# A change to a kernel

A Trainium2 kernel in raw Bass. Each change is traced through the code before it is run; then its result is given, and at the end why.

## The inputs

The reference program's inputs, by name, type and shape:

~~~text
x: float32 [4, 512, 512]
ctx_1024: float32 [4, 512, 256]
L0_attn_weight_qkv: float32 [768, 512]
L0_attn_weight_proj: float32 [512, 512]
L0_xattn_in_proj_w: float32 [512, 256]
L0_xattn_conv_w: float32 [512, 4]
L0_xattn_conv_b: float32 [512]
L0_xattn_x_proj_w: float32 [48, 512]
L0_xattn_dt_proj_w: float32 [512, 16]
L0_xattn_dt_proj_b: float32 [512]
L0_xattn_A_log: float32 [512, 16]
L0_xattn_D: float32 [512]
L0_ffn_lut: float32 [16]
L0_ffn_gate_idx: int32 [1376, 512]
L0_ffn_up_idx: int32 [1376, 512]
L0_ffn_down_idx: int32 [512, 1376]
~~~

## The kernel

This version passes the check below. Parts that the changes do not touch are left out, as marked.

~~~python
import concourse.bass as bass
from concourse import mybir
from contextlib import ExitStack
S, L, H = 4, 512, 512
QT, HD = 4, 32
DM, DI, DS, DR, TAPS = 256, 512, 16, 16, 4
P = 128
LQ = L // S
ET = DI // P
HT = H // P
CR = 4
DR_RING = 8
# ... lines 13 to 20 left out
def decoder_kernel(nc, xT, x, ctxT, wqkvT, wpT, ipT, chan, xpT, dtT, lut, idx, ident_c, headsum_c, spread_c,
# ... lines 22 to 32 left out
    with top:
# ... lines 34 to 43 left out
        layer(nc, top, ident, banks, (stats, meanvar, vareps, rstd, shift, minus_half), xT, x, ctxT, wqkvT, wpT,
              ipT, chan, xpT, dtT, ident_c, x1_scratch, y_scratch, y2_scratch, c_scratch, lut, idx, x2_scratch,
              wd_scratch, w0_scratch, out)
def layer(nc, top, ident, banks, ln, xT, x, ctxT, wqkvT, wpT, ipT, chan, xpT, dtT, ident_c, x1_scratch,
          y_scratch, y2_scratch, c_scratch, lut, idx, x2_scratch, wd_scratch, w0_scratch, out):
# ... lines 49 to 94 left out
    with ffn_buffers as ctx:
        def sb(name, shape, dt=f32):
            return ctx.enter_context(nc.sbuf_tensor(name, shape, dt))
        table = sb("table", [P, 16])
        table_gap = sb("table_gap", [P, 8])
# ... lines 100 to 120 left out
        (ip_in, ch_in, ident_in, wqkv_in, wp_in, w_in, ctx_in, xT_in, x_in, negA_ready, setup_done, mask_ready, half_ready,
# ... lines 122 to 126 left out
         rstd_ready, mean_rstd_ready, shift_ready, x1_ready, c_stored, x1_out, y_out, ysum_out) = [sem(n) for n in (
# ... lines 128 to 132 left out
             "rstd_ready mean_rstd_ready shift_ready x1_ready c_stored x1_out y_out ysum_out").split()]
# ... lines 134 to 137 left out
        G0 = DS * S - DS // 2
        N_W = 3
        OWN_FROM = 3
        WARM = 4
        DOWN = (3, 2, 1)
        N_ROW = len(DOWN)
        nth = lambda s: S - 1 - s
        PV = [(i, j) for i in DOWN for j in range(i + 1)]
        N_PV = len(PV)
        pv_done = lambda i: sum(k + 1 for k in DOWN if k >= i)
        DT_JOBS = lambda m: [(kind, m, e + d) for e in (0, 2) for kind in ("dt", "expneg") for d in (0, 1)]
        RAMP_JOBS = ([("in", 0, et) for et in range(ET)] + [("kv", 0, s) for s in range(S - 1)] + [("xp", 0, 0)] + DT_JOBS(0)
                     + [("bt", 0, 0), ("kv", 0, 3), ("q", 0, 3)] + [("uT", 0, lc) for lc in range(S)]
                     + [("dT", 0, lc) for lc in range(S)] + [("q", 0, 2), ("q", 0, 1)])
        NEXT_AT = {(0, 0): ("in", 0), (0, 1): ("in", 1), (0, 2): ("in", 2), (0, 3): ("in", 3),
                   (4, 2): ("kv", 0), (4, 3): ("kv", 1), (6, 0): ("kv", 2), (6, 1): ("kv", 3),
                   (7, 1): ("uT", 2), (7, 2): ("uT", 3), (8, 0): ("dt", 0), (8, 1): ("dt", 1),
                   (10, 0): ("dt", 2), (10, 1): ("dt", 3), (12, 0): ("q", 3), (12, 1): ("q", 2), (12, 2): ("q", 1),
                   (12, 3): ("dT", 0), (13, 0): ("dT", 1), (13, 1): ("dT", 2), (13, 2): ("dT", 3)}
        ALSO_AT = {(4, 1): ("xp", 0), (6, 1): ("bt", 0), (7, 0): ("uT", 0)}
# ... lines 158 to 167 stand in the diff
            if (n, et) in att_at:
                out.append(("att", b, att_at[n, et]))
            if b + 1 < S:
                for table in (ALSO_AT, NEXT_AT, THEN_AT):
                    if (n, et) in table:
                        kind, i = table[n, et]
                        out.append((kind, b + 1, i))
                        if kind == "dt" and i % 2:
                            out += [("expneg", b + 1, i - 1), ("expneg", b + 1, i)]
            proj_at = PROJ_AT if b + 1 < S else LAST_PROJ_AT
            if (n, et) in proj_at:
                out.append(("proj", b, proj_at[n, et]))
            return out
        ORDERED = RAMP_JOBS + [job for b in range(S) for n in range(DS) for et in range(ET) for job in jobs_of(b, n, et)]
        N_RAMP = len(RAMP_JOBS)
        BANK = [at % 8 if at < N_RAMP else NB + at % (8 - NB) for at in range(len(ORDERED))]
        bank_of = lambda job: BANK[ORDERED.index(job)]
        def group_sum(g):
            if g >= G0:
                return ysum_out, ET * (g - G0) + ET
# ... lines 188 to 205 left out
        def bank_freed(job):
            at = ORDERED.index(job)
            before = [ORDERED[i] for i in range(at) if BANK[i] == BANK[at]]
# ... lines 209 to 236 left out
        first_table, first_gap, first_wait = flat_decay[:, 0:16], flat_decay[:, 16:24], flat_decay[:, 24:40]
        first_bit = lambda k: first_words.bitcast(u8).rearrange("p (n four) -> p n four", four=4)[:, :, k]
        FIRST_MUX = [(0, 1, 1), (2, 3, 1), (0, 2, 2), (4, 5, 1), (6, 7, 1), (4, 6, 2), (0, 4, 3)]
        first_idx_in, first_lut_in, first_gap_step, first_bits_step, first_leaf_ready, first_mux_ready, first_stored, first_in = [
            sem(n) for n in ("first_idx_in first_lut_in first_gap_step first_bits_step first_leaf_ready "
# ... lines 242 to 248 left out
        (gate_ready, gated, yT_out, x1y_ready, stat2_ready, mv2_ready, ve2_ready, rstd2_ready,
         shift2_ready, x2_ready, x2T_out, x2hi_ready, x2lo_ready, lut_in, gap_ready, bits_ready,
         spread_ready, diff_ready, leaf_ready, leaf7_ready, mux_ready, whi_ready, wlo_ready, wd_stored, gate_up_out, silu_ready,
         h_ready, wdhi_ready, wdlo_ready, hghi_ready, hglo_ready, group_step, hhi_ready, hlo_ready, down_out, x2_in,
         res4_ready, stat4_ready, mv4_ready, ve4_ready, rstd4_ready, shift4_ready, out_ready, stored) = [
             sem(n) for n in (
                 "gate_ready gated yT_out x1y_ready stat2_ready mv2_ready ve2_ready rstd2_ready "
                 "shift2_ready x2_ready x2T_out x2hi_ready x2lo_ready lut_in gap_ready bits_ready "
                 "spread_ready diff_ready leaf_ready leaf7_ready mux_ready whi_ready wlo_ready wd_stored gate_up_out silu_ready "
# ... lines 258 to 305 left out
        with nc.Block() as block:
            @block.sync
            def _(sp):
# ... lines 309 to 320 left out
                def load_x(c):
# ... lines 322 to 324 left out
                    elif c:
# ... lines 326 to 330 left out
                def repeat_c(g):
# ... lines 332 to 338 left out
                    sp.dma_start(crep[:, g % CR, :], c_scratch[m, n:n + 1, :].to_broadcast([P, L]))\
# ... lines 340 to 348 left out
                    sp.wait_ge(hc_ready, UN * m + 2 * ET)
                    sp.dma_start(y2_rows[:, m], group(DS * m + 1)).then_inc(odd_first, 16)
                def load_idx(kind, f):
                    first = 0 if kind == "gate_up" else 2 * H
                    par = side(kind, f)
                    sp.dma_start(idx_sb[:, par, 0:wide(kind)], idx[f, :, first:first + wide(kind)])\
                        .then_inc(idx_in[par], 16)
                def chunk_done(kind, f):
                    sp.wait_ge(mux_ready, nth_chunk(kind, f) * 7 + 7)
                def store_x2(b):
                    sp.wait_ge(x2_ready, b * 4 + 4)
                    sp.dma_start(x2_scratch[b].rearrange("(t p) h -> p t h", p=P), x1b[b]).then_inc(x2_out[b], 16)
                def store_wd(f):
                    chunk_done("down", f)
                    sp.dma_start(wd_scratch[f], w_down[:]).then_inc(wd_stored, 16)
                def load_row(b):
                    sp.wait_ge(*group_sum(DS * b + DS - 2))
# ... lines 366 to 371 stand in the diff
                sp.dma_start(first_words, idx[0, :, 0:2 * H]).then_inc(first_idx_in, 16)
                sp.dma_start(wqkv[:], wqkvT.rearrange("(t p) n -> p t n", p=P)).then_inc(wqkv_in, 16)
                load_ctx(1)
                sp.dma_start(wp[:], wpT.rearrange("(t p) n -> p t n", p=P)).then_inc(wp_in, 16)
                load_x(0)
                store_c(0)
                for g in range(CR - 1):
                    repeat_c(g)
                store_skip(0)
                for b in range(S):
                    for n in range(DS):
                        g = DS * b + n + CR - 1
                        if n == 0 and b == 0:
                            load_xT(1)
                        if n == 3 and b:
                            store_x1(b - 1)
                        if n == 2 and b + 2 < S:
                            load_ctx(b + 2)
                        if n == 5 and 0 < b < S - 1:
                            load_x(b)
                        if n == 13 and b == S - 2:
                            load_x(b + 1)
                        if n == 6 and b + 1 < S:
                            store_c(b + 1)
                        if n == 13 and b + 2 < S:
                            load_xT(b + 2)
                        if n == 13 and b + 1 < S:
                            store_skip(b + 1)
                        if g < DS * S:
                            repeat_c(g)
                        if n == 0 and b == 0:
                            sp.wait_ge(first_mux_ready, 7)
                            sp.dma_start(w0_scratch, first_leaf(0)).then_inc(first_stored, 16)
                        if n == 2:
                            store_first_odd(b)
# ... lines 407 to 415 stand in the diff
                sp.wait_ge(decay_ready, UNITS)
# ... lines 417 to 422 stand in the diff
                load_idx("down", 0)
                store_x2(0)
                store_x2(1)
                store_x2(2)
                store_x2(3)
                chunk_done(*SECOND)
                load_idx("gate_up", 2)
                with sp.Fori(0, LAST - 2) as f:
                    chunk_done("down", f)
                    load_idx("down", f + 1)
                    store_wd(f)
                    chunk_done("gate_up", f + 2)
                    load_idx("gate_up", f + 3)
                chunk_done("down", LAST - 2)
                load_idx("down", LAST - 1)
                store_wd(LAST - 2)
                chunk_done("gate_up", LAST)
# ... lines 440 to 463 left out
            def _(pe):
# ... lines 465 to 534 left out
                def do_job(job):
# ... lines 536 to 543 left out
                    elif kind == "kv":
                        project_kv(m, i, bank)
                    elif kind == "q":
                        project_q(m, i, bank)
                    elif kind == "xp":
                        x_proj(m, bank)
                    elif kind == "bt":
                        b_transposed(m, bank)
                    elif kind == "dt":
                        delta_mm(m, i, bank)
                    elif kind == "uT":
                        u_transposed(m, i, bank)
                    elif kind == "dT":
                        delta_transposed(m, i, bank)
                    elif kind == "att":
# ... lines 559 to 570 left out
                def state_summed(g, et):
                    if g == G0 and et == 0:
# ... lines 573 to 578 left out
                    mm(banks[:, NB + et, :], ident[:], state[:, g % GR, et, :], start=g == G0, stop=False)\
                        .then_inc(ysum_out, 1)
                def rest_summed():
                    pe.wait_ge(y_in[S - 1], 16)
                    for et in range(ET):
                        mm(banks[:, NB + et, :], ident[:], y_last[:, et, :], start=False, stop=True)\
                            .then_inc(ysum_out, 1)
# ... lines 586 to 592 left out
                for k in range(UNITS):
# ... lines 594 to 596 left out
                    if k // ET - 3 >= G0:
# ... lines 598 to 601 left out
                def y_over(k):
# ... lines 603 to 605 left out
                    elif k == S:
# ... lines 607 to 615 left out
                def x2_over(k):
                    b, lts = HALVES[k]
                    pe.wait_ge(x2_ready, 2 * k + 2)
                    if k % S:
                        pe.wait_ge(x2lo_ready, 2 * k)
                    for ht in range(HT):
                        for i, lt in enumerate(lts):
                            at = ht % 2 * 2 + i
                            last = nc.tensor.transpose(banks[:, x2T_bank(k, ht // 2), at * P:(at + 1) * P],
                                                       x1b[b][:, lt, ht * P:(ht + 1) * P], ident[:])
                        if ht % 2:
                            last.then_inc(x2T_out, 1)
                def gate_up(f, par, blocks=range(TB), first=False, halves=range(2)):
                    pe.wait_ge(wlo_ready, f + 1)
                    for tb in blocks:
                        if first:
                            pe.wait_ge(x2lo_ready, 4 + 4 * tb)
                            pe.wait_ge(x1y_ready, 8 + tb // 2 * 8)
                        else:
                            pe.wait_ge(h_ready, f * 4 - 3 + tb)
                        for w in halves:
                            for t in range(HT):
                                for n, (ws, xs) in enumerate(((0, 0), (0, 1), (1, 0))):
                                    last = mm(banks[:, 2 * tb + w, :], wgu[par][:, w, ws, t * P:(t + 1) * P],
                                              x2T[:, tb, xs, t, :],
                                              start=t == 0 and n == 0, stop=t == HT - 1 and n == 2)
                        if 1 in halves:
                            last.then_inc(gate_up_out, 1)
                y_over(0)
                rest_summed()
                y_over(1)
# ... lines 647 to 655 stand in the diff
                    gate_up(f + 1, 0)
                def down(bank, f, hi, lo):
                    rows = P if f < FT - 1 else FLAST
                    for n, (h, w) in enumerate(((hi, wd[0]), (hi, wd[1]), (lo, wd[0]))):
                        last = mm(banks[:, bank, :], h[0:rows], w[0:rows, f, :],
                                  start=f == 0 and n == 0, stop=f == FT - 1 and n == 2)
                    return last
                pe.wait_ge(h_ready, FT * 4)
                for f in range(FT):
                    pe.wait_ge(wdlo_ready, f + 1)
                    pe.wait_ge(hglo_ready, f + 1)
                    for t in range(GT):
                        last = down(t, f, *[hg[f % 2][s][:, t * P:(t + 1) * P] for s in range(2)])
                        if f == FT - 1:
                            last.then_inc(down_out, 1)
                    if f < FT - 1:
                        last.then_inc(group_step, 1)
                def four_tiles(t0, first=False):
                    for d in range(4):
                        pe.wait_ge(hlo_ready, t0 + d - GT + 1)
                        if not first:
                            pe.wait_ge(res4_ready, t0 + d - 3)
                        for f in range(FT):
                            last = down(4 + d, f, h_hi[d % 2][:, f, :], h_lo[d % 2][:, f, :])
                        last.then_inc(down_out, 1)
                four_tiles(GT, first=True)
                with pe.Fori(2 * GT, TT - 3, 4) as t0:
                    four_tiles(t0)
            @block.scalar
            def _(act):
                A = nc.scalar.activation
                act.dma_start(ch[:], chan).then_inc(ch_in, 16)
                act.dma_start(ident[:], ident_c).then_inc(ident_in, 16)
                act.dma_start(xp_w[:], xpT.rearrange("(t p) n -> p t n", p=P)).then_inc(w_in, 16)
# ... lines 690 to 696 stand in the diff
                    if et == 0 and m:
                        act.wait_ge(u_ready, ET * m)
                        act.wait_ge(delta_ready, ET * m)
                    act.wait_ge(inproj_out, ET * m + et + 1)
                    A(conv_in[:, et, :], banks[:, bank_of(("in", m, et)), :], ACT.Identity, bias=conv_b(et),
                      scale=conv_w(et, TAPS - 1)).then_inc(xp_ready, 1)
                def silu_u(m):
                    if m:
                        act.wait_ge(y_init, 16 * m)
                    for et in range(ET):
                        act.wait_ge(tap_ready, (TAPS - 1) * (ET * m + et + 1))
                        A(u[:, et, :], conv_in[:, et, :], ACT.Silu).then_inc(u_ready, 1)
                    nc.scalar.preload_act_table_set("natural_log_exp_and_others")
                def keep_kv(c, s):
                    if s == 0 and c:
                        act.wait_ge(pv_step, N_PV * c)
                        act.wait_ge(att_out, S * (c - 1) + att_nth(0) + 1)
                    act.wait_ge(kv_out, S * c + s + 1)
# ... lines 715 to 784 left out
                def decays(g):
                    m, n = divmod(g, DS)
                    for et in range(ET):
                        k = ET * g + et
                        if n == 0:
                            act.wait_ge(delta_ready, ET * m + et + 1)
                        if k == 0:
                            act.wait_ge(first_mux_ready, 7)
                        if k >= DR_RING:
                            act.wait_ge(scan_ready, k - DR_RING + 1)
                        A(decay[:, k % DR_RING, :], delta[m % 2][:, et, :], ACT.Exp, scale=negA[:, et, n:n + 1])\
                            .then_inc(decay_ready, 1)
# ... lines 797 to 799 left out
                for s in range(S - 1):
                    keep_kv(0, s)
                keep_bc(0)
                softplus_parts(0, (0, 1))
                softplus_parts(0, (2, 3))
                keep_bt(0)
                keep_kv(0, 3)
                keep_uT(0)
                decays(0)
                scale_input(0)
                scale_input(1)
                decays(1)
                exp_scores(0)
                skip_term(0)
                for b in range(S):
                    more = b + 1 < S
                    m = c = b + 1
                    for n in range(DS):
# ... lines 818 to 835 stand in the diff
                                    keep_in(m, et)
                            elif n == 2:
                                silu_u(m)
                            elif n == 4:
                                keep_bc(m)
                                keep_kv(c, 0)
                                keep_kv(c, 1)
                            elif n == 5:
                                keep_kv(c, 2)
                                keep_kv(c, 3)
                                keep_bt(m)
                            elif n == 6:
                                keep_uT(m)
                            elif n == 7:
                                softplus_parts(m, (0, 1))
                            elif n == 9:
                                softplus_parts(m, (2, 3))
                            elif n == 10:
                                skip_term(m)
                            elif n == 13:
# ... lines 856 to 863 left out
                def norm_apply(k):
                    b, lts = HALVES[k]
                    act.wait_ge(shift2_ready, k + 1)
                    for i, lt in enumerate(lts):
                        A(x1b[b][:, lt, :], x1b[b][:, lt, :], ACT.Identity, bias=shift[:, lt:lt + 1],
                          scale=rstd[:, lt:lt + 1]).then_inc(x2_ready, 1)
                def x2T_hi(k):
# ... lines 871 to 873 left out
                    elif h == 0:
# ... lines 875 to 880 left out
                def leaves(kind, f, js=range(7)):
# ... lines 882 to 884 left out
                    for j in js:
                        if j == 0:
                            if not first and kind == "gate_up":
                                act.wait_ge(wlo_ready, f)
                            elif not first:
                                act.wait_ge(wd_stored, f * 16)
                        elif j in LEAF_AFTER:
                            act.wait_ge(mux_ready, q * 7 + LEAF_AFTER[j])
                        elif not (kind == "gate_up" and isinstance(f, int) and f == 1):
                            act.wait_ge(mux_ready, q * 7 - 7 + LEAF_AFTER_LAST[j])
                        A(buffer(LEAF_ROLE[j], kind, parity), bit_of(0, kind, parity), ACT.Identity,
                          bias=table[:, 2 * j:2 * j + 1], scale=table_gap[:, j:j + 1]).then_inc(leaf_ready, 1)
                def high_part(f, par):
                    if isinstance(f, int) and f == 0:
                        act.wait_ge(first_in, 16)
                    else:
                        act.wait_ge(mux_ready, nth_chunk("gate_up", f) * 7 + 7)
                    if not isinstance(f, int) or f >= 2:
                        act.wait_ge(gate_up_out, f * 4 - 4)
                    A(wgu[par][:, :, 0, :], w_gu[:], ACT.Copy).then_inc(whi_ready, 1)
                def silus(f, tb):
                    act.wait_ge(gate_up_out, f * 4 + tb + 1)
                    if not isinstance(f, int) or f or tb >= 2:
                        act.wait_ge(h_ready, f * 4 + tb - 1)
                    A(silu[:, tb % 2, :], banks[:, 2 * tb, :], ACT.Silu).then_inc(silu_ready, 1)
                early, late = range(4), range(4, 7)
                gates(0)
                gates(1)
                gates(2)
# ... lines 914 to 929 stand in the diff
                high_part(1, 1)
                def tile(f, par):
                    leaves("down", f)
                    if not isinstance(f, int):
                        silus(f, 0)
                    leaves("gate_up", f + 2, early)
                    if not isinstance(f, int):
                        silus(f, 1)
                    leaves("gate_up", f + 2, late)
                    silus(f, 2)
                    silus(f, 3)
                    high_part(f + 2, par)
                tile(0, 0)
                with act.Fori(1, LAST - 2, 2) as f:
                    tile(f, 1)
                    tile(f + 1, 0)
                for f in (LAST - 1, LAST):
# ... lines 947 to 967 left out
            def _(dve):
                V = nc.vector
                def earlier_taps(m, et):
                    dve.wait_ge(xp_ready, ET * m + et + 1)
                    for back in range(1, TAPS):
                        if back > 1:
                            dve.wait_ge(tap_ready, (TAPS - 1) * (ET * m + et) + back - 1)
                        V.scalar_tensor_tensor(conv_in[:, et, back:], banks[:, bank_of(("in", m, et)), 0:L - back],
                                               conv_w(et, TAPS - 1 - back), conv_in[:, et, back:], ALU.mult, ALU.add)\
                            .then_inc(tap_ready, 1)
                def head_products(c, i):
# ... lines 979 to 987 left out
                    V.tensor_tensor(buf[:, 0:i + 1, :].rearrange("p j (t d) -> p j t d", d=P),
                                    banks[:, bank_of(("q", c, i)), :].rearrange("p (t d) -> p t d", d=P).unsqueeze(1)
                                    .to_broadcast(shape),
                                    kv[:, 0:i + 1, 0:P].unsqueeze(2).to_broadcast(shape), ALU.mult)\
# ... lines 992 to 1009 left out
                def softplus(m, pair):
# ... lines 1011 to 1018 left out
                    for et in pair:
                        dve.wait_ge(rounded_ready, ET * m + et + 1)
                        V.tensor_tensor(t(et), t(et), full(et), ALU.subtract).then_inc(rest_ready, 1)
# ... lines 1022 to 1028 left out
                def du_product(m, lc):
                    dve.wait_ge(uT_ready, S * m + lc + 1)
                    dve.wait_ge(deltaT_out, S * m + lc + 1)
                    V.tensor_tensor(duT[m % 2][:, lc, :], banks[:, bank_of(("dT", m, lc)), :], duT[m % 2][:, lc, :],
                                    ALU.mult)\
# ... lines 1034 to 1046 left out
                def scan(k):
# ... lines 1048 to 1054 left out
                    if on_vector(g, et):
                        V.tensor_tensor_scan(banks[:, k % NB, :], decay[:, k % DR_RING, :], banks[:, k % NB, :], 0.0,
                                             ALU.mult, ALU.add).then_inc(scan_kept, 1)
                        dve.wait_ge(scan_kept, own_count(g))
                        dve.wait_ge(crep_in[g % CR], 16 * (g // CR) + 16)
                        V.tensor_tensor(state[:, g % GR, et, :], banks[:, k % NB, :], crep[:, g % CR, :], ALU.mult)\
                            .then_inc(scan_ready, 1)
                        return
                    V.tensor_tensor_scan(state[:, g % GR, et, :], decay[:, k % DR_RING, :], banks[:, k % NB, :], 0.0,
                                         ALU.mult, ALU.add).then_inc(scan_ready, 1)
                def spread_bits(kind, f):
# ... lines 1066 to 1068 left out
                    V.tensor_scalar(words, words, float(SPREAD), None, ALU.mult).then_inc(spread_ready, 1)
# ... lines 1070 to 1091 left out
                def gate_y(b):
# ... lines 1093 to 1098 left out
                    if b == S - 1:
                        for et in range(ET):
                            dve.wait_ge(ysum_out, ET * (DS * S - G0) + et + 1)
                            V.tensor_tensor(yb[b][:, et, :], banks[:, NB + et, :], gate[b][:, et, :], ALU.mult)\
                                .then_inc(gated, 1)
                    else:
                        V.tensor_tensor(yb[b], yb[b], gate[b], ALU.mult).then_inc(gated, 1)
# ... lines 1106 to 1124 left out
                def norm_shift(k):
                    cols = slice(HALVES[k][1][0], HALVES[k][1][-1] + 1)
                    dve.wait_ge(rstd2_ready, k + 1)
                    V.scalar_tensor_tensor(shift[:, cols], meanvar[:, cols, 0], -1.0, rstd[:, cols],
                                           ALU.mult, ALU.mult).then_inc(shift2_ready, 1)
                def x2T_lo(k):
# ... lines 1131 to 1133 left out
                    for j in range(2):
                        dve.wait_ge(x2hi_ready, 2 * k + j + 1)
                        V.tensor_tensor(x2T[:, b, 1, 2 * j:2 * j + 2, h * 2 * P:(h + 1) * 2 * P],
                                        banks[:, x2T_bank(k, j), :].rearrange("p (t n) -> p t n", t=2),
                                        x2T[:, b, 0, 2 * j:2 * j + 2, h * 2 * P:(h + 1) * 2 * P].bitcast(f32),
                                        ALU.subtract).then_inc(x2lo_ready, 1)
                def inner(f, tb):
                    dve.wait_ge(silu_ready, f * 4 + tb + 1)
                    V.tensor_tensor(hT[:, f, tb * 512:(tb + 1) * 512], silu[:, tb % 2, :],
                                    banks[:, 2 * tb + 1, :], ALU.mult).then_inc(h_ready, 1)
                def first_selects(steps):
                    for m in steps:
                        kept, other, bit = FIRST_MUX[m]
                        dve.wait_ge(first_leaf_ready, max(kept, other) + 1 if m < 6 and bit == 1 else 8)
                        if m in (2, 5, 6):
                            dve.wait_ge(first_mux_ready, m)
                        V.memset(first_wait[:, m:m + 1], 0.0)
                        V.copy_predicated(first_leaf(kept), first_bit(bit), first_leaf(other)).then_inc(first_mux_ready, 1)
                V.memset(score[:], MASKED).then_inc(mask_ready, 1)
# ... lines 1153 to 1180 stand in the diff
                head_sums(0, 3)
                head_products(0, 2)
                head_sums(0, 2)
                head_products(0, 1)
                head_sums(0, 1)
                row_maximum(0)
                TAPS_AT = {(1, 2): 0, (1, 3): 1, (2, 0): 2, (2, 1): 3}
                QK_AT = {(11, 2): 3, (11, 3): 2, (12, 1): 1}
# ... lines 1189 to 1195 stand in the diff
                    for n in range(DS):
                        for et in range(ET):
                            at = (n, et)
                            scan(UN * b + ET * n + et)
                            if b == 0 and at == (0, 1):
                                row_inverse(0)
                            if more:
                                if at in TAPS_AT:
                                    earlier_taps(m, TAPS_AT[at])
                                if at in QK_AT:
                                    head_products(c, QK_AT[at])
                                if at in SUMS_AT:
                                    head_sums(c, SUMS_AT[at])
                                if at in ((9, 0), (11, 0)):
                                    softplus(m, (0, 1) if n == 9 else (2, 3))
                                if at in DU_AT:
                                    du_product(m, DU_AT[at])
                                if at == (12, 3):
                                    row_maximum(c)
                                if at == (14, 2):
                                    row_inverse(c)
# ... lines 1217 to 1227 stand in the diff
                norm_stats(1)
                norm_shift(0)
                norm_stats(2)
                norm_shift(1)
# ... lines 1232 to 1237 stand in the diff
                spread_bits(*SECOND)
                norm_stats(4)
                single_bits(*SECOND)
                norm_shift(3)
                x2T_lo(2)
                for k in range(5, 2 * S):
                    norm_stats(k)
                    norm_shift(k - 1)
                    x2T_lo(k - 2)
                    select(*SECOND, (k - 5,), then=("down", 0))
                norm_shift(7)
                x2T_lo(6)
                select(*SECOND, (3,), then=("down", 0))
                x2T_lo(7)
                select(*SECOND, (4,))
                inner(0, 0)
                select(*SECOND, (5,))
                inner(0, 1)
# ... lines 1256 to 1275 left out
                for f in range(FT):
                    dve.wait_ge(wdhi_ready, f + 1)
                    V.tensor_tensor(wd[1][:, f, :], w_ring[f % 3], wd[0][:, f, :].bitcast(f32), ALU.subtract)\
                        .then_inc(wdlo_ready, 1)
                    dve.wait_ge(hghi_ready, f + 1)
                    V.tensor_tensor(hg[f % 2][1], hT[:, f, 0:GT * P], hg[f % 2][0].bitcast(f32), ALU.subtract)\
                        .then_inc(hglo_ready, 1)
                for what, t in ORDER:
                    if what == "split":
                        dve.wait_ge(hhi_ready, t - GT + 1)
                        V.tensor_tensor(h_lo[t % 2], hT[:, :, t * P:(t + 1) * P], h_hi[t % 2].bitcast(f32),
                                        ALU.subtract).then_inc(hlo_ready, 1)
# ... lines 1288 to 1301 left out
                    V.scalar_tensor_tensor(shift[:, j:j + 1], meanvar[:, j, 0:1], -1.0, rstd[:, j:j + 1],
                                           ALU.mult, ALU.mult).then_inc(shift4_ready, 1)
            @block.gpsimd
            def _(pool):
                G = nc.gpsimd
                def softmax_difference(c):
# ... lines 1308 to 1310 left out
                    G.tensor_tensor(prob[:], score[:], rowmax[:].unsqueeze(2).to_broadcast([P, S, S, NH]),
                                    ALU.subtract).then_inc(sub_ready, 1)
                def softmax_quotient(c):
                    pool.wait_ge(inv_ready, c + 1)
                    G.tensor_tensor(prob[:], prob[:], rowinv[:].unsqueeze(2).to_broadcast([P, S, S, NH]), ALU.mult)\
                        .then_inc(prob_ready, 1)
                def weighted_values(c, at):
                    i, j = PV[at]
                    buf = prod_a if i in (3, 1) else prod_b
                    if at == 0:
# ... lines 1321 to 1324 left out
                    G.tensor_tensor(buf[:, j, :].rearrange("p (t g d) -> p t g d", t=QT, d=HD),
                                    prob[:, i, j, :].rearrange("p (t g) -> p t g", g=4).unsqueeze(3)
                                    .to_broadcast(shape),
                                    kv[:, j, P:2 * P].rearrange("p (g d) -> p g d", d=HD).unsqueeze(1)
                                    .to_broadcast(shape), ALU.mult).then_inc(pv_step, 1)
                def output_product(k):
# ... lines 1331 to 1336 left out
                    G.tensor_tensor(state[:, g % GR, et, :], state[:, g % GR, et, :], crep[:, g % CR, :], ALU.mult)\
# ... lines 1338 to 1348 left out
                def add_odd_sum(b):
                    last = min(DS * b + DS, G0)
                    pool.wait_ge(*group_sum(last - 2))
                    pool.wait_ge(*group_sum(last - 1))
                    pool.dma_start(y_rows[:, b], y2_rows[:, b], accum_op=ALU.add, max_dma_last_dim=4 * ET * L)\
                        .then_inc(y_out, 16)
                def add_odd_to_row(b):
                    pool.wait_ge(y_in[b], 16)
                    pool.wait_ge(*group_sum(DS * b + DS - 1))
                    pool.dma_start(taken[b][:, 0:ROW], y2_rows[:, b], accum_op=ALU.add).then_inc(odd_in[b], 16)
                def norm_factors(c):
                    pool.wait_ge(mv_ready, S * c + S)
                    G.tensor_scalar(vareps[:], meanvar[:, :, 1], EPS, None, ALU.add).then_inc(ve_ready, 1)
                    pool.wait_ge(ve_ready, c + 1)
                    if c:
                        pool.wait_ge(x1_ready, S * c)
                    G.tensor_tensor(rstd[:], vareps[:], minus_half[:], ALU.pow).then_inc(rstd_ready, 1)
                    pool.wait_ge(rstd_ready, c + 1)
                    G.tensor_tensor(shift[:], meanvar[:, :, 0], rstd[:], ALU.mult).then_inc(mean_rstd_ready, 1)
                    pool.wait_ge(mean_rstd_ready, c + 1)
                    G.tensor_scalar(shift[:], shift[:], -1.0, None, ALU.mult).then_inc(shift_ready, 1)
# ... lines 1370 to 1382 stand in the diff
                    c = b + 1
                    for n in range(DS):
                        for et in range(ET):
                            at = (n, et)
                            k = UN * b + ET * n + et
                            output_product(k)
                            if et == 1 and ET <= k < ET * G0 + ET:
                                add_group(k // ET - 1)
                            if k == 2:
                                softmax_quotient(0)
                            w = k - 3 if b == 0 else k - UN * b
                            if 0 <= w < 7:
                                weighted_values(b, w)
                            if at in ((2, 3), (3, 0)):
                                weighted_values(b, 7 + n - 2)
                            if more:
                                if at == (12, 3):
                                    softmax_difference(c)
                                elif at == (14, 2):
                                    softmax_quotient(c)
                            if not more and at == (11, 3):
# ... lines 1404 to 1411 stand in the diff
                    pool.wait_ge(ve2_ready, k + 1)
                    pool.wait_ge(*((x2_ready, 2 * k - 2) if k >= 2 else (x1_ready, S * S)))
                    G.tensor_tensor(rstd[:, cols], vareps[:, cols], minus_half[:, cols], ALU.pow)\
                        .then_inc(rstd2_ready, 1)
                def last_leaf(kind, f):
                    q, parity = nth_chunk(kind, f), side(kind, f)
                    pool.wait_ge(bits_ready, q + 1)
                    if not (kind == "gate_up" and isinstance(f, int) and f == 1):
                        pool.wait_ge(mux_ready, q * 7)
                    G.tensor_tensor(pool_wait_here[:, 1:2], minus_half[:, 0:1], minus_half[:, 0:1], ALU.add)
                    G.tensor_scalar(buffer(4, kind, parity), bit_of(0, kind, parity), table_gap[:, 7:8],
                                    table[:, 14:15], ALU.mult, ALU.add).then_inc(leaf7_ready, 1)
                def low_part(f, par):
                    pool.wait_ge(whi_ready, f + 1)
                    G.tensor_tensor(wgu[par][:, :, 1, :], w_gu[:], wgu[par][:, :, 0, :].bitcast(f32),
                                    ALU.subtract).then_inc(wlo_ready, 1)
                for k in range(4):
# ... lines 1429 to 1432 left out
                pool.wait_ge(gap_ready, 1)
# ... lines 1434 to 1446 left out
                for what, t in ORDER:
                    if what == "norm":
# ... lines 1449 to 1452 left out
                        G.tensor_tensor(rstd[:, j:j + 1], vareps[:, j:j + 1], minus_half[:, j:j + 1], ALU.pow)\
                            .then_inc(rstd4_ready, 1)
def kernel(**inputs):
# ... lines 1456 to 1482 left out
    arrays = {
# ... lines 1484 to 1492 left out
        "lut": arr("L0_ffn_lut").reshape(1, 16),
# ... lines 1494 to 1508 left out
~~~

## The check

Each version is built for the chip and then run in the instruction-level simulator with its race detector on. The run must end, and the outputs must be finite and agree with the reference within bounds. A version can fail by a data race, a semaphore race, a deadlock, NaN or inf, wrong values, a read of memory that it has not written, or a refusal by the build. The simulator fills memory that was never written with NaN and refuses most reads of bytes that still belong to an earlier tile. The race detector takes semaphore waits and drains, with what follows from them, as order. Queue order serves between TensorE's matmuls and transposes, except in the row-tile case below; on another engine it does not order a compute instruction's write after an earlier compute instruction's read, whatever the distance. It also counts as data races, when nothing orders them, two engines on one PSUM bank and 32-partition quadrant, reads included; two matmuls from different row tiles of one tiling mode into one bank and quadrant; and two Pool instructions in which different Q7 cores both read or both write the same 16 partitions, the cores being counted from each operand's start partition. A wait on an engine's compute instruction covers its earlier compute instructions. Most reads of SBUF or PSUM bytes last written under another tensor's name are refused, padding included.

## Change 1, to the kernel above

~~~diff
--- before.py
+++ after.py
@@ -158,10 +158,10 @@
         THEN_AT = {(7, 0): ("uT", 1)}
         ATT_ORDER = (3, 0, 2, 1)
         ATT_AT = {(3, 0): 3, (3, 1): 0, (4, 1): 2, (6, 0): 1}
-        LAST_ATT_AT = {(3, 3): 3, (4, 0): 0, (4, 2): 2, (6, 1): 1}
+        LAST_ATT_AT = {(3, 0): 3, (3, 1): 0, (4, 0): 2, (5, 0): 1}
         att_nth = ATT_ORDER.index
         PROJ_AT = {(14, 1): 3, (14, 2): 2, (14, 3): 1, (15, 0): 0}
-        LAST_PROJ_AT = {(5, 1): 3, (5, 3): 2, (7, 0): 1, (7, 2): 0}
+        LAST_PROJ_AT = {(5, 1): 3, (5, 3): 2, (6, 1): 1, (6, 3): 0}
         def jobs_of(b, n, et):
             out = []
             att_at = ATT_AT if b + 1 < S else LAST_ATT_AT
@@ -366,6 +366,7 @@
                     sp.dma_start(x1b[b][:, 0:3, :], x1_scratch[b].rearrange("(t p) h -> p t h", p=P)[:, 0:3, :])\
                         .then_inc(x1_in[b], 16)
                     sp.dma_start(yb[b], y_scratch[b].rearrange("(p t) l -> p t l", p=P)).then_inc(y_in[b], 16)
+                sp.dma_start(first_table, lut.to_broadcast([P, 16])).then_inc(first_lut_in, 16)
                 sp.dma_start(ip[:], ipT.rearrange("(t p) n -> p t n", p=P)).then_inc(ip_in, 16)
                 load_ctx(0)
                 load_xT(0)
@@ -407,9 +408,9 @@
                         if b == S - 1 and n == 8:
                             sp.wait_ge(shift_ready, S)
                             sp.wait_ge(x1_out, 16 * (S - 1))
-                        if b == S - 1 and 8 <= n < 8 + S - 1:
+                        if b == S - 1 and 8 <= n < 8 + S - 2:
                             load_row(n - 8)
-                        if b == S - 1 and n == 13:
+                        if b == S - 1 and n == 11:
                             sp.dma_start(table[:], lut.to_broadcast([P, 16])).then_inc(lut_in, 16)
                             sp.wait_ge(y_out, 16)
                             sp.dma_start(y_last, y_scratch[b].rearrange("(p t) l -> p t l", p=P)).then_inc(y_in[b], 16)
@@ -417,6 +418,7 @@
                 sp.wait_ge(scaled_ready, S * DS * S)
                 sp.dma_start(x1b[S - 1][:, 0:3, :], x1_scratch[S - 1].rearrange("(t p) h -> p t h", p=P)[:, 0:3, :])\
                     .then_inc(x1_in[S - 1], 16)
+                load_row(2)
                 sp.wait_ge(first_stored, 16)
                 sp.dma_start(w_gu[:].rearrange("p w n -> p (w n)"), w0_scratch).then_inc(first_in, 16)
                 load_idx(*SECOND)
@@ -647,9 +649,9 @@
                 for k in range(2 * S):
                     if k + 2 < 2 * S:
                         y_over(k + 2)
+                    x2_over(k)
                     if 3 <= k < 7:
                         gate_up(0, 0, ((k - 3) // 2,), first=True, halves=((k - 3) % 2,))
-                    x2_over(k)
                 gate_up(0, 0, (2, 3), first=True)
                 with pe.Fori(1, FT - 1, 2) as f:
                     gate_up(f, 1)
@@ -690,7 +692,6 @@
                 act.dma_start(dt_w[2 * DS:3 * DS, :], dtT).then_inc(w_in, 16)
                 act.dma_start(dt_w[3 * DS:3 * DS + 1, :].rearrange("o (t p) -> o t p", t=ET),
                               chan[:, :, TAPS + 1:TAPS + 2].rearrange("p t o -> o t p"), allow_slow_non_contiguous=True)                    .then_inc(w_in, 16)
-                act.dma_start(first_table, lut.to_broadcast([P, 16])).then_inc(first_lut_in, 16)
                 act.wait_ge(ch_in, 16)
                 A(negA[:], a_log, ACT.Exp).then_inc(negA_ready, 1)
                 def keep_in(m, et):
@@ -818,18 +819,21 @@
                         g = DS * b + n + 2
                         if g < DS * S:
                             scale_input(g)
+                        if g < DS * S and more:
                             decays(g)
                         if n == 0 and b:
                             normalized(b - 1)
-                        if n == (2 if more else 3):
+                        if n == 2:
                             keep_attT(b, 3)
                             keep_attT(b, 0)
-                        elif n == 4:
+                        elif n == (4 if more else 3):
                             keep_attT(b, 2)
-                        elif n == (5 if more else 6):
+                        elif n == (5 if more else 4):
                             keep_attT(b, 1)
-                        if n == 9 and not more:
+                        if n == 8 and not more:
                             normalized(b)
+                        if g < DS * S and not more:
+                            decays(g)
                         if more:
                             if n == 0:
                                 for et in range(ET):
@@ -914,16 +918,15 @@
                 gates(3)
                 high_part(0, 0)
                 norm_apply(0)
-                norm_apply(1)
                 act.wait_ge(gap_ready, 1)
                 act.wait_ge(ysum_out, ET * (DS * S - G0) + ET)
-                WITH_HALF = {2: (0,), 3: (1, 2), 4: (3,)}
+                WITH_HALF = {2: (0,), 3: (1,), 4: (2,), 5: (3,)}
                 for k in range(2 * S):
                     x2T_hi(k)
                     if k in WITH_HALF:
                         leaves(*SECOND, WITH_HALF[k])
-                    if k + 2 < 2 * S:
-                        norm_apply(k + 2)
+                    if k + 1 < 2 * S:
+                        norm_apply(k + 1)
                 leaves(*SECOND, (4, 5, 6))
                 silus(0, 0)
                 silus(0, 1)
@@ -1153,28 +1156,23 @@
                 dve.wait_ge(mask_ready, 1)
                 V.memset(score[:, 0, 0, :], 0.0).then_inc(setup_done, 1)
                 V.memset(bc_dt[2 * DS:4 * DS, :], 1.0).then_inc(setup_done, 1)
-                dve.wait_ge(first_lut_in, 16)
-                first_pairs = first_table.rearrange("p (j two) -> p j two", two=2)
-                V.tensor_tensor(first_gap, first_pairs[:, :, 1], first_pairs[:, :, 0], ALU.subtract).then_inc(first_gap_step, 1)
-                dve.wait_ge(first_gap_step, 1)
-                V.tensor_scalar(first_gap, first_gap, 0.5, None, ALU.mult).then_inc(first_gap_step, 1)
                 dve.wait_ge(ch_in, 16)
                 for et in range(ET):
                     earlier_taps(0, et)
-                    if et == 1:
+                    if et == 0:
                         dve.wait_ge(first_idx_in, 16)
                         V.tensor_scalar(first_words, first_words, float(SPREAD), None, ALU.mult).then_inc(first_bits_step, 1)
-                    elif et == 2:
+                    elif et == 1:
                         dve.wait_ge(first_bits_step, 1)
                         V.tensor_scalar(first_words, first_words, BYTE_BITS, None, ALU.bitwise_and)\
                             .then_inc(first_bits_step, 1)
                 dve.wait_ge(negA_ready, 1)
                 V.tensor_scalar(negA[:], negA[:], -1.0, None, ALU.mult).then_inc(setup_done, 1)
                 dve.wait_ge(setup_done, 3)
-                first_selects(range(5))
+                first_selects(range(6))
                 softplus(0, (0, 1))
                 softplus(0, (2, 3))
-                first_selects((5, 6))
+                first_selects((6,))
                 head_products(0, 3)
                 for lc in range(S):
                     du_product(0, lc)
@@ -1189,7 +1187,7 @@
                 SUMS_AT = {(11, 3): 3, (12, 0): 2, (12, 2): 1}
                 DU_AT = {(12, 3): 0, (13, 0): 1, (13, 1): 2, (13, 2): 3}
                 RES_AT = {(14, 1): 3, (14, 2): 2, (15, 0): 1, (15, 1): 0}
-                LAST_RES_AT = {(5, 2): 3, (6, 0): 2, (7, 1): 1, (7, 3): 0}
+                LAST_RES_AT = {(5, 2): 3, (6, 0): 2, (6, 2): 1, (7, 0): 0}
                 for b in range(S):
                     more = b + 1 < S
                     m = c = b + 1
@@ -1217,11 +1215,12 @@
                             res_at = RES_AT if more else LAST_RES_AT
                             if at in res_at:
                                 residual(b, res_at[at])
-                dve.wait_ge(lut_in, 16)
-                pairs = table[:].rearrange("p (j two) -> p j two", two=2)
-                V.tensor_tensor(table_gap[:], pairs[:, :, 1], pairs[:, :, 0], ALU.subtract).then_inc(diff_ready, 1)
-                dve.wait_ge(diff_ready, 1)
-                V.tensor_scalar(table_gap[:], table_gap[:], 0.5, None, ALU.mult).then_inc(gap_ready, 1)
+                def second_gap():
+                    dve.wait_ge(lut_in, 16)
+                    pairs = table[:].rearrange("p (j two) -> p j two", two=2)
+                    V.tensor_tensor(table_gap[:], pairs[:, :, 1], pairs[:, :, 0], ALU.subtract).then_inc(diff_ready, 1)
+                    dve.wait_ge(diff_ready, 1)
+                    V.tensor_scalar(table_gap[:], table_gap[:], 0.5, None, ALU.mult).then_inc(gap_ready, 1)
                 gate_y(0)
                 gate_y(1)
                 norm_stats(0)
@@ -1232,6 +1231,7 @@
                 x2T_lo(0)
                 gate_y(3)
                 norm_stats(3)
+                second_gap()
                 gate_y(2)
                 norm_shift(2)
                 x2T_lo(1)
@@ -1370,13 +1370,18 @@
                 G.memset(state[:, 0, 0, :], 0.0).then_inc(zeros_ready, 1)
                 G.memset(minus_half[:], -0.5).then_inc(half_ready, 1)
                 pool.wait_ge(half_ready, 1)
+                pool.wait_ge(first_lut_in, 16)
+                first_pairs = first_table.rearrange("p (j two) -> p j two", two=2)
+                G.tensor_tensor(first_gap, first_pairs[:, :, 1], first_pairs[:, :, 0], ALU.subtract).then_inc(first_gap_step, 1)
+                pool.wait_ge(first_gap_step, 1)
+                G.tensor_scalar(first_gap, first_gap, 0.5, None, ALU.mult).then_inc(first_gap_step, 1)
                 pool.wait_ge(first_gap_step, 2)
                 pool.wait_ge(first_bits_step, 2)
                 for j in range(8):
                     G.tensor_tensor(first_wait[:, 8 + j:9 + j], minus_half[:, 0:1], minus_half[:, 0:1], ALU.add)
                     G.tensor_scalar(first_leaf(j), first_bit(0), first_gap[:, j:j + 1], first_table[:, 2 * j:2 * j + 1],
                                     ALU.mult, ALU.add).then_inc(first_leaf_ready, 1)
-                ODD_AT = {(13, 0): 0, (13, 3): 1, (14, 2): 2}
+                ODD_AT = {(13, 0): 0, (13, 3): 1}
                 softmax_difference(0)
                 for b in range(S):
                     more = b + 1 < S
@@ -1404,8 +1409,9 @@
                                 add_odd_sum(b)
                             if not more and at in ODD_AT:
                                 add_odd_to_row(ODD_AT[at])
-                            if at == ((15, 2) if more else (8, 1)):
+                            if at == ((15, 2) if more else (7, 1)):
                                 norm_factors(b)
+                add_odd_to_row(2)
                 def stage2_rstd(k):
                     b, lts = HALVES[k]
                     cols = slice(lts[0], lts[-1] + 1)
~~~

### Trace

1. Diff inventory, in order.
- LAST_ATT_AT and LAST_PROJ_AT: earlier attention and projection jobs in block b=3 (banks 4..7, att_out).
- SP: `first_table` load moved here from Act (first_lut_in). load_row is issued for rows 0 and 1 only at n=8, 9. The `table` and `y_last` loads move from n=13 to n=11. load_row(2) goes after the x1b[3] load.
- PE: x2_over(k) now precedes the first gate_up parts.
- Act: the `first_table` DMA leaves. In b=3, decays(g) goes after keep_attT and normalized. keep_attT moves to n=2, 3, 4 and normalized to n=8. norm_apply(1) leaves the front and the loop applies k+1. WITH_HALF is spread over k=2..5.
- DVE: first_gap arithmetic leaves. first_words steps move to et 0 and 1. first_selects splits 6+1. LAST_RES_AT is earlier. The table_gap arithmetic becomes second_gap(), called after norm_stats(3).
- Pool: first_gap arithmetic arrives. add_odd_to_row(2) goes after the loop. norm_factors(3) moves to (7,1).

2. Attention in b=3. Does Act, blocked in keep_attT before decays, starve PE? At n=2, g=52. Act issues scale_input(52), then needs att 3 and att 0, at PE (3,0) and (3,1). With scans in `banks[:, k % NB, :]` and NB=4, PE unit 51*4+1 needs scan 50*4+1. decays(50) ran at n=0 and decays(51) at n=1. At n=3, att 2 at (4,0) needs scan (3,0), group 51, already fed. At n=4, att 1 at (5,0) needs scan (4,0), group 52, fed at the end of n=2. Pool's pv number 9 comes at (3,0), behind output_product(204), which also rests on group 51. No cycle appears in the printed lines.

3. Projections and residuals. Proj 3, 2, 1, 0 at (5,1), (5,3), (6,1), (6,3); residuals at (5,2), (6,0), (6,2), (7,0). Each residual is later in unit order than its projection. keep_attT(1) finishes at Act n=4, before proj 1 at (6,1). Pool's norm_factors(3) at (7,1) waits `mv_ready` 16, reached through the residual at (7,0). Act's normalized(3) at n=8 needs shift_ready 4, which rests on groups up to 55; decays(57) was issued at n=7. The order holds.

4. Banks. Job order in b=3 is now att 3,0,2,1, then proj 3,2,1,0. BANK and bank_of are computed from ORDERED, so banks follow the new order. The y sums begin with `start=g == G0`, G0=56, three groups behind, so after (6,3). The guard lines 573 to 578 are left out.

5. SP at n=11 waits `y_out` 16. Pool gives it at (11,3), which needs crep for group 59. SP issued repeat_c(62) before the wait, so only group 63 is outstanding. This wait can be met. What `y_last` overlays is left out, so nothing is concluded there.

6. load_row(2) and add_odd_to_row(2). Pool waits `y_in[2]` after its loop. SP gets there after `decay_ready` UNITS and `scaled_ready` 256, both Act increments made inside the b loop. Act waits directly on Pool there only as far as (7,1); through DVE's scans it rests on later Pool products too, all inside Pool's loop. DVE's gate_y(2) follows gate_y(3), so the row can arrive late.

7. First table. Pool waits first_lut_in 16, subtracts (first_gap_step 1), waits 1, halves (2), waits 2, then makes the leaves. Both operations are SBUF only and legal on GpSimd. DVE select m=5 is (4,6,2): it waits first_leaf_ready 8 and first_mux_ready 5, which covers selects 3 and 4. m=6 waits 6. DVE's two first_words steps come before the first select, so no circle with Pool's `first_bits_step` wait.

8. table_gap. Who waits for gap_ready, and before what? Act's printed order after high_part(0, 0) is:
`norm_apply(0)`
`act.wait_ge(gap_ready, 1)`
`act.wait_ge(ysum_out, ET * (DS * S - G0) + ET)`
then `x2T_hi(0)` as the first call in `for k in range(2 * S)`.
Act therefore cannot start x2T_hi(0) until gap_ready is 1. The only printed increment of gap_ready is the second tensor_scalar in second_gap().

9. DVE's order after its block loop: gate_y(0), gate_y(1), norm_stats(0), norm_stats(1), norm_shift(0), norm_stats(2), norm_shift(1), x2T_lo(0), gate_y(3), norm_stats(3), second_gap(). Inside x2T_lo(0), with j=0, is `dve.wait_ge(x2hi_ready, 2 * k + j + 1)`, which is x2hi_ready >= 1. DVE must pass it before second_gap().

10. Could x2hi_ready be raised elsewhere? The body of x2T_hi is partly left out (lines 871 to 873, 875 to 880), but by its name and place it is the high-part copy on Act. No other printed code increments x2hi_ready. x2T_lo(0) subtracts `x2T[:, b, 0, ...]`, the high part that x2T_hi makes. Both ends of the circle are:
- Act: gap_ready 1 is needed before x2T_hi(0) can raise x2hi_ready.
- DVE: x2hi_ready 1 is needed before second_gap() can raise gap_ready.
The semaphores start at 0 and each engine runs its stream in order, so neither moves. Before the change the gap arithmetic stood ahead of gate_y(0), which kept this wait harmless.

11. Does DVE reach x2T_lo(0) at all? norm_shift(1) needs rstd2_ready 2. Pool's k=1 waits ve2_ready 2 and `x1_ready` 16, not x2_ready, so it passes. For k=3 Pool waits x2_ready 4, which needs norm_apply(1), now behind the blocked x2T_hi(0); Pool stalls as well. PE's x2_over(0) can run after norm_apply(0), but x2_over(1) needs x2_ready 4 and stalls.

12. PE order. x2_over(3) before gate_up(0, 0, (0,)) needs x2_ready 8 and x2lo_ready 6, which DVE and Act would supply for k up to 3. This adds no separate circle in the printed lines, and the stall of step 10 comes first.

13. Weighing. The circle over gap_ready and x2hi_ready depends on no timing and stands on every schedule. Possible overlays under the earlier loads (step 5, and load_row(0) behind an earlier shift_ready) rest on lines left out and are only possible. The forecast is that the run stops with Act waiting on gap_ready, DVE on x2hi_ready, and Pool, PE and SP behind them.

Verdict before the run: it deadlocks (chance of passing: 3 in 100).

### Result

The version deadlocked.

~~~text
DeadlockException: Deadlock detected!
simulate(): machine quiescent with 7 timeline(s) still parked — deadlock:
  Core 0: ACT waits for DVE, DVE waits for ACT.
  The program has branches, so an instruction said to be still to come may never run.
  Core 0: ACT is stuck at I-4849 (EventSemaphore, just before kernel.py:882): gap_ready (Sem220) is 0 and must be >= 1. DVE I-6804 (TensorScalarPtr, kernel.py:1223) would add 1, but comes 17 instructions after I-6772, where DVE is stuck.
  Core 0: DVE is stuck at I-6772 (TensorTensor, kernel.py:1139): x2hi_ready (Sem217) is 0 and must be >= 1. ACT I-4851 (Activation, kernel.py:882) would add 1, but comes 2 instructions after I-4849, where ACT is stuck; 15 more instructions would add to it.
  Core 0: SP is stuck at I-285 (DMACopy, kernel.py:360): x2_ready (Sem215) is 2 and must be >= 4. ACT I-4855 (Activation, kernel.py:872) would add 1, but comes 4 instructions after I-4849, where ACT is stuck; 13 more instructions would add to it.
  Core 0: PL is stuck at I-8340 (EventSemaphore, just before kernel.py:1420): ve2_ready (Sem212) is 3 and must be >= 4. DVE I-6800 (TensorScalarPtr, kernel.py:1127) would add 1, but comes 15 instructions after I-6772, where DVE is stuck; 4 more instructions would add to it.
  Core 0: PE is stuck at I-2693 (EventSemaphore, just before kernel.py:626): x2_ready (Sem215) is 2 and must be >= 4. ACT I-4855 (Activation, kernel.py:872) would add 1, but comes 4 instructions after I-4849, where ACT is stuck; 13 more instructions would add to it.
~~~

## Trying a fix

Steps 8 to 10 found this circle: ACT at I-4849 waits for `gap_ready` (0, needs 1), DVE at I-6772 for `x2hi_ready` (0, needs 1). Act's wait belongs directly before `leaves(*SECOND, WITH_HALF[k])`, its first printed need, so `second_gap()` keeps its place.

~~~diff
--- before.py
+++ after.py
@@ -919,5 +919,4 @@
                 high_part(0, 0)
                 norm_apply(0)
-                act.wait_ge(gap_ready, 1)
                 act.wait_ge(ysum_out, ET * (DS * S - G0) + ET)
                 WITH_HALF = {2: (0,), 3: (1,), 4: (2,), 5: (3,)}
@@ -925,4 +924,5 @@
                     x2T_hi(k)
                     if k in WITH_HALF:
+                        act.wait_ge(gap_ready, 1)
                         leaves(*SECOND, WITH_HALF[k])
                     if k + 1 < 2 * S:
~~~

`x2T_hi(0)` no longer needs `gap_ready`. At k=2, `norm_apply(2)` has already waited for `shift2_ready` 3, which DVE raises after `second_gap()`, so no new circle arises. DVE's block loop stays ordered before `x2T_hi(0)` through `norm_apply(0)` and `shift2_ready` 1. The printed waits through k=7 close in order. The remaining risk is a race or bank clash in the moved loads, `x2_over` or left-out lines, which the deadlock may have hidden. Chance of passing: 77 in 100.

The patched version passed the check.

The patched version passes, with ACT waiting for `gap_ready` before the leaves; it was not run on a chip. The patch cures the circle and gives up no part of the change: `second_gap()` stays where it was put. Of the four waits that it adds, only the one at k=2 can matter, and `norm_apply(2)` already implies even that. The forecast's "close in order" rests partly on left-out bodies. Calling `second_gap()` before `x2T_lo(0)` would open the circle too, but would take back part of its move; that was not run.

## Why change 1 failed

The deciding rule comes from the code and the message: two in-order streams each wait for an increment that stands later in the other. The passing kernel has the same early ACT wait, protected because its gap arithmetic preceded every `x2T_lo` on DVE. A chip would hang too (not run); the Trainium skill's page "Debugging Trainium Hangs" lists unsatisfiable semaphore waits as a usual cause.

The trace in hindsight. Steps 8 to 10 decided it and hold, but for a slip in step 8: `second_gap()` has a single `tensor_scalar`, the second of its two operations, and that one raises `gap_ready`. Step 11 names the wrong wait for Pool: "For k=3 Pool waits x2_ready 4". Pool's first wait for k=3 is `pool.wait_ge(ve2_ready, k + 1)`, and the message shows Pool stopped there, because `norm_stats(3)` stands after `x2T_lo(0)`; the x2_ready wait was not reached. Step 11's PE stall is confirmed. Step 10 inferred the `x2hi_ready` increment from name and place; the message confirms it. The doubts about overlays in steps 5 and 13 did not stop the patched version, which keeps those loads unchanged.

To carry over. When a block that raises a semaphore is moved later on one engine, list every wait it now follows, and check that no engine waiting for that semaphore must first pass that wait before one of them can be satisfied, directly or through further engines.
